# A change to a kernel

A Trainium2 kernel in raw Bass. Each change is traced through the code before it is run; then its result is given, and at the end why.

## The inputs

From the reference program:

~~~python
kernel_name = 'mk_hybrid_d1_jaxref_r8_f18a81'
~~~

The reference program's inputs, by name, type and shape:

~~~text
L0_attn_a_hidden_states: float32 [1, 2048, 256]
L0_attn_a_Wq_idx: float32 [256, 256]
L0_attn_a_bq_idx: float32 [256]
L0_attn_a_Wk_idx: float32 [256, 256]
L0_attn_a_bk_idx: float32 [256]
L0_attn_a_idx_w: float32 [4]
L0_attn_a_w_ctrl: float32 [256]
L0_attn_a_b_ctrl: float32 []
L0_attn_a_Wq: float32 [256, 3072]
L0_attn_a_W_dkv: float32 [256, 128]
L0_attn_a_kv_norm_w: float32 [64]
L0_attn_a_W_ukv: float32 [64, 4096]
L0_attn_a_Wo: float32 [2048, 256]
L0_attn_b_w_dkv: float32 [128, 256]
L0_attn_b_w_q: float32 [256, 256]
L0_attn_b_w_uk: float32 [256, 128]
L0_attn_b_w_uv: float32 [256, 128]
L0_attn_b_w_o: float32 [256, 256]
L0_ffn_gate_w: float32 [256, 8]
L0_ffn_w1: float32 [8, 256, 224]
L0_ffn_w2: float32 [8, 224, 256]
L0_ffn_w3: float32 [8, 256, 224]
L0_ffn_sw1: float32 [256, 224]
L0_ffn_sw2: float32 [224, 256]
L0_ffn_sw3: float32 [256, 224]
L0_ffn_expert_bias: float32 [8]
~~~

## The kernel

This version passes the check below. Parts that the changes do not touch are left out, as marked.

~~~python
from contextlib import ExitStack
import concourse.bass as bass
from concourse import mybir
F32 = mybir.dt.float32
F32R = mybir.dt.float32r
BF16 = mybir.dt.bfloat16
U32 = mybir.dt.uint32
I32 = mybir.dt.int32
ALU = mybir.AluOpType
ACT = mybir.ActivationFunctionType
AX = mybir.AxisListType
P = 128
S = 2048
D = 256
NT = S // P
KC = D // P
CH = 512
NCH = S // CH
LN_EPS = 1e-5
NEG = -1.0e9
HA, DN, DR, DV, RANK = 16, 128, 64, 128, 64
HALF = DR // 2
# ... lines 23 to 29 stand in the diff
SLOPE = 0.0625
KVB = 128
SCALE_B = float(DHB) ** -0.5
R_LO, R_HI2, R_ALIBI, R_MAX = 16, 32, 48, 49
HIDE = -1.0e30
# ... lines 35 to 50 left out
class Chain:
    def __init__(self, eng, sem):
        self.eng, self.sem, self.n = eng, sem, 0
    def step(self, ins):
        ins.then_inc(self.sem, 1)
        self.n += 1
    def wait(self, back=0):
        self.eng.wait_ge(self.sem, self.n - back if back else self.n)
class Phase(ExitStack):
# ... lines 60 to 62 left out
    def sb(self, name, shape, dt=F32):
        return self.enter_context(self.nc.sbuf_tensor(f"{self.tag}_{name}", shape, dt))
    def sem(self, name):
        self.used.append(self.enter_context(self.nc.semaphore(f"{self.tag}_{name}")))
# ... lines 67 to 75 left out
def layernorm(nc, tag, x, xT, bank, ident, mean, rstd, keep=None, gate_w=None, gate_in=None, logits=None, load=None):
    DEEP = 4
    with Phase(nc, tag) as phase:
        sb, sem = phase.sb, phase.sem
# ... lines 80 to 83 left out
        xn = [sb(f"xn{p}", [P, D]) for p in range(DEEP)] if keep is None else []
# ... lines 85 to 95 left out
        def normal(t):
            return xn[t % DEEP][:] if keep is None else keep[:, t, :]
        with nc.Block() as block:
# ... lines 99 to 103 left out
            def _(dve):
# ... lines 105 to 124 left out
                for t in range(NT):
                    if keep is None and t >= DEEP:
# ... lines 127 to 179 left out
def index_mask(nc, arg, x, xT, psum, bank, const, bias, bias_at, q_rows):
    with Phase(nc, "ix") as phase:
        sb, sem = phase.sb, phase.sem
# ... lines 183 to 195 left out
        with Phase(nc, "ixp") as inner:
# ... lines 197 to 215 left out
            with nc.Block() as block:
# ... lines 217 to 232 left out
                def _(pe):
                    pe.wait_ge(loaded, LOADS * 16)
                    for n in range(HI * NCH):
                        h, c = divmod(n, NCH)
# ... lines 237 to 248 left out
                def _(act):
                    act.wait_ge(loaded, LOADS * 16)
                    for n in range(HI * NCH):
                        h, c = divmod(n, NCH)
# ... lines 253 to 258 left out
                def _(dve):
                    chain = Chain(dve, dve_step)
                    dve.wait_ge(loaded, LOADS * 16)
                    for k in range(KC):
                        chain.step(nc.vector.tensor_copy(ctrl_wide[:, k, :], ctrl[:, k:k + 1].to_broadcast([P, P])))
                    chain.wait()
                    nc.vector.tensor_reduce(pooled[:], xT[:], AX.X, ALU.add).then_inc(pooled_ready, 1)
                    for n in range(HI * NCH):
                        h, c = divmod(n, NCH)
# ... lines 268 to 314 left out
def index_scores(nc, tag, g, xT, psum, w_q, b_q, q_stack, k_stack, k_lo, q_alone, relu, weight, scores, high, low):
# ... lines 316 to 319 left out
    def pair(h):
        return psum[:, h * WIDE:(h + 1) * WIDE]
    with Phase(nc, tag) as phase:
# ... lines 323 to 331 left out
        with nc.Block() as block:
# ... lines 333 to 350 left out
            def _(pe):
                for n in range(HI * QC):
                    c, h = divmod(n, HI)
                    for k in range(KC):
                        last = nc.tensor.matmul(pair(h)[:, c * CH:(c + 1) * CH], w_q[:, k, h, :, :].rearrange("p a d -> p (a d)"),
# ... lines 356 to 359 left out
                for u in range(UNITS):
                    t, half = divmod(u, HALVES)
                    if half == 0:
                        pe.wait_ge(staged, 2 * (t + 1))
                    for h in range(HI):
# ... lines 365 to 368 left out
                        for part, (queries, keys) in enumerate(((q_stack[:, h, t * P:(t + 1) * P], k_stack[:, h, :]),
                                                                (q_alone[t % 2][:, h, :], k_lo[:, h // 2, :]))):
                            for c in range(2):
                                cols = slice(half * WIDE + c * CH, half * WIDE + (c + 1) * CH)
                                last = nc.tensor.matmul(pair(h)[:, c * CH:(c + 1) * CH], queries, keys[:, cols],
# ... lines 374 to 376 left out
            def _(act):
                for n in range(HI * QC):
                    c, h = divmod(n, HI)
                    act.wait_ge(projected, n + 1)
                    nc.scalar.activation(q_stack[:, h, c * CH:(c + 1) * CH], pair(h)[:, c * CH:(c + 1) * CH], ACT.Identity,
                                         bias=b_q[:, h:h + 1]).then_inc(high_done, 1)
                for u in range(UNITS):
                    for h in range(HI):
# ... lines 385 to 387 left out
                        nc.scalar.activation(relu[:, h, :], pair(h), ACT.Relu).then_inc(relu_done, 1)
            @block.vector
            def _(dve):
                for n in range(HI * QC):
                    c, h = divmod(n, HI)
                    rows, cols = low(h), slice(c * CH, (c + 1) * CH)
                    dve.wait_ge(high_done, n + 1)
                    nc.vector.scalar_tensor_tensor(out=q_stack[rows, h, cols], in0=pair(h)[rows, c * CH:(c + 1) * CH],
                                                   scalar=b_q[rows, h:h + 1], in1=q_stack[rows, h, cols].bitcast(F32),
                                                   op0=ALU.add, op1=ALU.subtract).then_inc(low_done, 1)
                for u in range(UNITS):
                    t, half = divmod(u, HALVES)
# ... lines 400 to 408 left out
def index_threshold(nc, tag, g, arg, xT, bank, const, scores, kth, masked, junk_act, row, flag, aim, shift, places, best,
# ... lines 410 to 431 left out
    with Phase(nc, tag) as phase:
# ... lines 433 to 457 left out
        with nc.Block() as block:
            @block.sync
            def _(sp):
# ... lines 461 to 467 left out
                for n, name in enumerate(("cos_q", "sin_q", "neg_sin_q")):
                    sp.dma_start(rope[:, n], arg[name]).then_inc(rope_in, 16)
                for n in range(2 * PAIRS):
                    t, i = divmod(n, 2)
# ... lines 472 to 476 left out
            def _(pool):
                pool.wait_ge(rope_in, 3 * 16)
                for n in range(PAIRS):
                    cos = rope[:, 0, n, :].unsqueeze(1).unsqueeze(1).to_broadcast([P, HEADS, 2, HALF])
                    sin, neg_sin = (rope[:, m, n, :].unsqueeze(1).to_broadcast([P, HEADS, HALF]) for m in (1, 2))
# ... lines 482 to 561 left out
            def _(pe):
                pe.wait_ge(absorb_in, 2 * 16)
                for n in range(HG * KC):
                    h, c = divmod(n, KC)
# ... lines 566 to 592 left out
            def _(dve):
# ... lines 594 to 602 left out
                    one.step(tensor(at["step"], at["high"], at["low"], ALU.subtract))
# ... lines 604 to 611 left out
                    step(tensor(at["step"], at["at_lo"], at["at_hi"], ALU.subtract))
# ... lines 613 to 623 left out
                    step(tensor(at["step"], at["hi"], at["lo"], ALU.subtract))
                    wait()
                    step(tensor(at["step"], at["step"], at["part"], ALU.mult))
# ... lines 627 to 697 left out
                before = chain.n
                with dve.Fori(0, PROBES - 1) as r:
                    chain.n = r * PROBE_STEPS + before
                    count(r)
                    probe(first=False)
                chain.n = before + (PROBES - 1) * PROBE_STEPS
# ... lines 704 to 717 left out
                step(tensor(pick[:], places[:].unsqueeze(1).to_broadcast(wide), row["rank"][:].unsqueeze(2).to_broadcast(wide),
# ... lines 719 to 767 left out
def prepare_a(nc, arg, x, xT, bank, const, k_hi, k_lo, c_stack, w_out, nowhere):
    with Phase(nc, "pa") as phase:
        sb, sem = phase.sb, phase.sem
# ... lines 771 to 801 left out
        with nc.Block() as block:
# ... lines 803 to 847 left out
            def _(act):
# ... lines 849 to 866 left out
                nc.scalar.activation(nowhere[:], bank[5][:, 0:D], ACT.Copy)
            @block.vector
            def _(dve):
# ... lines 870 to 888 left out
                chain.step(nc.vector.tensor_tensor(sq[:], raw[:, :, 0:RANK],
                                                   rms[:].unsqueeze(2).to_broadcast([P, NT, RANK]), ALU.mult))
                chain.wait()
                nc.vector.tensor_tensor(keys[:, :, 0:RANK], sq[:],
                                        norm_w[:].unsqueeze(1).to_broadcast([P, NT, RANK]), ALU.mult).then_inc(keys_ready, 1)
# ... lines 894 to 901 left out
def attention_a(nc, arg, x, xT, bank, const, k_hi, k_lo, c_stack, bias, w_out, nowhere, q_rows):
    NG = HA // GH
    chunks = [(t + 4) // 4 for t in range(NT)]
    QB = [GH * sum(chunks[:t]) for t in range(NT + 1)]
    TB = [t * (t + 1) // 2 for t in range(NT + 1)]
    QN, TN = QB[NT], TB[NT]
    RING = 4
    DEEP = 4
    SUMS = 4
    with Phase(nc, "aa") as phase:
        sb, sem = phase.sb, phase.sem
# ... lines 913 to 918 left out
        pt_lo = [sb(f"pt_lo{n}", [P, GH * P], F32R) for n in range(RING)]
        out_t = sb("out_t", [P, GH * P])
        y_out = [sb(f"y_out{p}", [P, 2 * D]) for p in range(GH // 2)]
        chunk_max = [sb(f"chunk_max{p}", [P, GH, NCH]) for p in range(2)]
        neg_max = [sb(f"neg_max{p}", [P, GH]) for p in range(SUMS)]
        total = [sb(f"total{p}", [P, GH]) for p in range(SUMS)]
        inv = [sb(f"inv{p}", [P, GH]) for p in range(SUMS)]
        filled = [sb(f"filled{p}", [P, GH]) for p in range(2)]
        empty = [sb(f"empty{p}", [P, 1]) for p in range(2)]
        no_key = sb("no_key", [P, 1])
        twice = sb("twice", [P, GH])
        spread = sb("spread", [P, D])
        q_in = [sem(f"q_in{p}") for p in range(DEEP)]
        q_hi_done = sem("q_hi_done")
        q_lo_done = sem("q_lo_done")
        scores_ready = sem("scores_ready")
# ... lines 935 to 944 left out
        inv_done = sem("inv_done")
# ... lines 946 to 948 left out
        spread_done = sem("spread_done")
        x_added = sem("x_added")
        emptied = sem("emptied")
        no_key_set = sem("no_key_set")
# ... lines 953 to 986 stand in the diff
                def load(i, t):
                    g = i * NT + t
                    sp.wait_ge(q_lo_done, g + 1)
                    at = slice(g, g + 1) if isinstance(g, int) else bass.ds(g, 1)
                    sp.dma_start(q_row[t % DEEP][:], q_rows[at].rearrange("a p n -> p (a n)")).then_inc(q_in[t % DEEP], 16)
                with sp.Fori(0, NG) as i:
# ... lines 993 to 995 left out
            def _(pool):
                def split_queries(i, t):
                    pool.wait_ge(q_hi_done, i * NT + t + 1)
                    nc.gpsimd.tensor_tensor(q_lo[t % 2][:], q_row[t % DEEP][:], q_hi[t % 2][:].bitcast(F32),
                                            ALU.subtract).then_inc(q_lo_done, 1)
                def clear_empty(i, t):
                    g = i * NT + t
                    pool.wait_ge(total_turned, g + 1 + SUMS)
                    nc.gpsimd.tensor_tensor(twice[:], neg_max[t % SUMS][:], neg_max[t % SUMS][:], ALU.add)
                    nc.gpsimd.tensor_scalar(filled[t % 2][:], neg_max[t % SUMS][:], no_key[:, 0:1], None,
                                            ALU.is_lt).then_inc(filled_done, 1)
                    if isinstance(i, int):
                        nc.gpsimd.tensor_scalar(empty[t % 2][:], neg_max[t % SUMS][:, 0:1], no_key[:, 0:1], None,
                                                ALU.is_ge).then_inc(emptied, 1)
                    pool.wait_ge(filled_done, g + 1)
                    nc.gpsimd.tensor_tensor(inv[t % SUMS][:], inv[t % SUMS][:], filled[t % 2][:], ALU.mult).then_inc(inv_done, 1)
                def add(i, t, pair):
                    g = i * NT + t
                    if isinstance(i, int) and pair == 0:
                        pool.wait_ge(emptied, t + 1)
                        if t:
                            pool.wait_ge(nowhere_added, t)
                        nc.gpsimd.tensor_tensor(spread[:], nowhere[:], empty[t % 2][:].to_broadcast([P, D]),
                                                ALU.mult).then_inc(spread_done, 1)
                        pool.wait_ge(spread_done, t + 1)
                        pool.wait_ge(x_added, g * GH + 4 * GH)
                        nc.gpsimd.tensor_tensor(x[:, t, :], spread[:], x[:, t, :], ALU.add).then_inc(nowhere_added, 1)
                        pool.wait_ge(nowhere_added, t + 1)
                    pool.wait_ge(y_taken, (g + SUMS) * (GH // 2) + pair + 1)
                    for h in range(2 * pair, 2 * pair + 2):
                        pool.wait_ge(x_added, g * GH + h + 4 * GH)
                        nc.gpsimd.tensor_tensor(x[:, t, :], y_out[pair][:, h % 2 * D:(h % 2 + 1) * D], x[:, t, :],
                                                ALU.add).then_inc(x_added, 1)
                def before():
                    pool.sem_inc(q_lo_done, DEEP)
                    pool.sem_inc(x_added, 4 * GH)
                    pool.sem_inc(inv_done, SUMS)
                    for t in range(2):
# ... lines 1034 to 1050 stand in the diff
                    g, n = i * NT + t, i * QN + QB[t] + h * chunks[t] + c
                    w = min(CH, (t + 1) * P - c * CH)
                    if h == 0 and c == 0:
                        pe.wait_ge(q_lo_done, g + 1 + DEEP)
                    pe.wait_ge(scores_out, n + 1)
                    out = score_bank[(QB[t] + h * chunks[t] + c) % 2]
                    cols, head = slice(c * CH, c * CH + w), slice(h * P, (h + 1) * P)
                    nc.tensor.matmul(out[:, 0:w], q_hi[t % 2][:, head], k_hi[:, cols], start=True, stop=False)
                    nc.tensor.matmul(out[:, 0:w], q_hi[t % 2][:, head], k_lo[:, cols], start=False, stop=False)
                    nc.tensor.matmul(out[:, 0:w], q_lo[t % 2][:, head], k_hi[:, cols], start=False,
                                     stop=True).then_inc(scores_ready, 1)
                def turn(i, t, j):
                    g, n = i * NT + t, i * TN + TB[t] + j
                    if j == 0:
                        pe.wait_ge(exp_done, g * GH + GH)
                    pe.wait_ge(pt_lo_done, n + 1)
                    for h in range(GH):
                        last = nc.tensor.transpose(turn_bank[(TB[t] + j) % RING][:, h * P:(h + 1) * P],
                                                   prob[t % 2][h][:, j * P:(j + 1) * P], const["ident"][:])
                    last.then_inc(turned, 1)
                def weigh(i, t, j):
                    g, n = i * NT + t, i * TN + TB[t] + j
                    out, ring = out_bank, (TB[t] + j) % RING
                    pe.wait_ge(pt_lo_done, n + 1 + RING)
                    if j == 0:
                        pe.wait_ge(kept, g + 1)
                    nc.tensor.matmul(out[:], c_stack[:, j, :], pt_hi[ring][:], start=j == 0, stop=j == t,
                                     skip_group_check=True)
                    nc.tensor.matmul(out[0:RANK, :], c_stack[:, j, 0:RANK], pt_lo[ring][:], start=False, stop=j == t,
                                     skip_group_check=True).then_inc(pv_done, 1)
                def leave(i, t, pair):
                    g = i * NT + t
                    pe.wait_ge(kept, g + 1 + 1)
                    pe.wait_ge(y_taken, (g + SUMS) * (GH // 2) + pair)
                    for h in range(2 * pair, 2 * pair + 2):
                        head = i * GH + h
                        last = nc.tensor.matmul(y_bank[:, h % 2 * D:(h % 2 + 1) * D], out_t[:, h * P:(h + 1) * P],
                                                w_out[:, head if isinstance(head, int) else bass.ds(head, 1), :],
                                                start=True, stop=True)
                    last.then_inc(y_ready, 1)
                def before():
                    pe.sem_inc(turned, TN)
                    pe.sem_inc(pv_done, RING)
                    pe.sem_inc(y_ready, GH // 2)
# ... lines 1095 to 1114 stand in the diff
                    act.wait_ge(q_in[t % DEEP], (i * (NT // DEEP) + t // DEEP + 1) * 16)
                    act.wait_ge(scores_ready, i * QN + (QB[t - 1] if t else QB[NT - 1] - QN) + QN)
                    nc.scalar.activation(q_hi[t % 2][:], q_row[t % DEEP][:], ACT.Copy).then_inc(q_hi_done, 1)
                def exponentials(i, t, h):
                    g, L = i * NT + t, (t + 1) * P
                    act.wait_ge(max_ready, g * GH + h + 1)
                    if h == 0:
                        act.wait_ge(total_turned, g + 1)
                    nc.scalar.activation(prob[t % 2][h][:, 0:L], prob[t % 2][h][:, 0:L], ACT.Exp,
                                         bias=neg_max[t % SUMS][:, h:h + 1],
                                         accum_out=total[t % SUMS][:, h:h + 1]).then_inc(exp_done, 1)
                def split_turned(i, t, j):
                    n = i * TN + TB[t] + j
                    act.wait_ge(turned, n + 1 + TN)
                    act.wait_ge(pv_done, n + 1)
                    nc.scalar.activation(pt_hi[(TB[t] + j) % RING][:], turn_bank[(TB[t] + j) % RING], ACT.Copy).then_inc(pt_hi_done, 1)
                def keep(i, t):
                    g = i * NT + t
                    act.wait_ge(pv_done, i * TN + TB[t + 1] + RING)
                    act.wait_ge(y_ready, (g + 1) * (GH // 2))
                    nc.scalar.activation(out_t[:], out_bank, ACT.Copy).then_inc(kept, 1)
                def take_out(i, t, pair):
                    g = i * NT + t
                    act.wait_ge(y_ready, (g + 1) * (GH // 2) + pair + 1)
                    act.wait_ge(x_added, (g - 1) * GH + 2 * pair + 2 + 4 * GH)
                    if pair == 0:
                        act.wait_ge(inv_done, g + 1 + SUMS)
                    for h in range(2 * pair, 2 * pair + 2):
                        half = slice(h % 2 * D, (h % 2 + 1) * D)
                        last = nc.scalar.activation(y_out[pair][:, half], y_bank[:, half], ACT.Copy,
                                                    scale=inv[t % SUMS][:, h:h + 1])
                    last.then_inc(y_taken, 1)
                def before():
                    act.sem_inc(kept, 1)
                    act.sem_inc(y_taken, SUMS * GH // 2)
                    for t in range(2):
# ... lines 1151 to 1171 stand in the diff
                    g, n = i * NT + t, i * QN + QB[t] + h * chunks[t] + c
                    w = min(CH, (t + 1) * P - c * CH)
                    if h == 0 and c == 0:
                        dve.wait_ge(inv_done, g + 1)
                        dve.wait_ge(turned, i * TN + (TB[t - 1] if t else TB[NT - 1] - TN) + TN)
                    dve.wait_ge(scores_ready, n + 1 + QN)
                    dve.sem_inc(take_go, 1)
                    nc.vector.tensor_tensor_reduce(prob[t % 2][h][:, c * CH:c * CH + w],
                                                   score_bank[(QB[t] + h * chunks[t] + c) % 2][:, 0:w],
                                                   bias[:, TRI[t] + c * CH:TRI[t] + c * CH + w], 1.0, -BIG, ALU.add, ALU.max,
                                                   chunk_max[t % 2][:, h, c:c + 1]).then_inc(scores_out, 1)
                    if c == chunks[t] - 1:
                        dve.wait_ge(scores_out, n + 1 + 2)
                        nc.vector.tensor_reduce(neg_max[t % SUMS][:, h:h + 1], chunk_max[t % 2][:, h, 0:c + 1], AX.X, ALU.max,
                                                negate=True).then_inc(max_ready, 1)
                def split_turned(i, t, j):
                    n = i * TN + TB[t] + j
                    ring = (TB[t] + j) % RING
                    dve.wait_ge(pt_hi_done, n + 1)
                    nc.vector.tensor_tensor(pt_lo[ring][:], turn_bank[(TB[t] + j) % RING], pt_hi[ring][:].bitcast(F32),
                                            ALU.subtract).then_inc(pt_lo_done, 1)
                def invert(i, t):
                    g = i * NT + t
                    dve.wait_ge(exp_done, g * GH + GH)
                    dve.wait_ge(y_taken, (g + 1) * (GH // 2))
                    nc.vector.reciprocal(inv[t % SUMS][:], total[t % SUMS][:]).then_inc(total_turned, 1)
                def before():
                    dve.sem_inc(scores_out, 2)
                    dve.sem_inc(pt_lo_done, RING)
# ... lines 1201 to 1214 stand in the diff
        w_dkv = sb("w_dkv", [P, KC, KVB])
        w_q = sb("w_q", [P, KC, D])
        w_uk = sb("w_uk", [P, D])
        w_uv = sb("w_uv", [P, D])
# ... lines 1219 to 1227 left out
        FIRST_Q, FIRST_K, FIRST_V, ALL = NCH, NCH + KC * NCH, NCH + 2 * KC * NCH, NCH + 2 * KC * NCH + NT // 2
        with nc.Block() as block:
# ... lines 1230 to 1245 left out
            def _(pe):
                pe.wait_ge(loaded, 4 * 16)
                for n in range(ALL):
# ... lines 1249 to 1257 left out
                    elif n < FIRST_K:
                        m, c = divmod(n - FIRST_Q, NCH)
# ... lines 1260 to 1262 left out
                    elif n < FIRST_V:
                        m, c = divmod(n - FIRST_K, NCH)
# ... lines 1265 to 1274 left out
            def _(act):
                for n in range(ALL):
# ... lines 1277 to 1280 left out
                    elif n < FIRST_V:
                        m, c = divmod((n - FIRST_Q) % (KC * NCH), NCH)
# ... lines 1283 to 1290 left out
            def _(dve):
                for n in range(FIRST_Q, FIRST_V):
                    m, c = divmod((n - FIRST_Q) % (KC * NCH), NCH)
# ... lines 1294 to 1299 left out
def attention_b(nc, arg, x, xT, psum, bank, const, stash, values):
    GB = 4
    NG = HB // GB
    DEEP, LATE = 4, 5
# ... lines 1304 to 1309 left out
    ALL = NG * NQ
    EVENTS = NG * NCH
    def order():
        steps = []
        def scores(m):
            return [("s", m, h) for h in (1, 0, 3, 2)] if m < ALL else []
        def turns(m):
            return [("turn", m // NQ * NCH + ENDS.index(m % NQ))] if 0 <= m < ALL and m % NQ in ENDS else []
        for m in range(LEAD):
            steps += scores(m) + turns(m - 1)
        for i in range(ALL + 3):
            fresh = scores(i + LEAD)
            for h in range(GB):
                if i < ALL:
                    steps.append(("t", i, h))
                steps += fresh[h:h + 1]
            if 1 <= i <= ALL:
                steps += [("weigh", i - 1, h) for h in range(GB)]
                if (i - 1) % NQ in ENDS:
                    steps.append(("keep", (i - 1) // NQ * NCH + ENDS.index((i - 1) % NQ)))
            steps += turns(i + LEAD - 1)
            if i >= 2 and (i - 2) % NQ in ENDS and (i - 2) // NQ < NG:
                steps.append(("flip", (i - 2) // NQ * NCH + ENDS.index((i - 2) % NQ)))
        return steps
    STEPS = order()
    SLOT = {what: n for n, what in enumerate(w for w in STEPS if w[0] in ("t", "turn", "flip"))}
    PIECE = {what: n for n, what in enumerate(w for w in STEPS if w[0] == "s")}
    SLOTS_USED, PAIRS = len(SLOT), len(PIECE) // 2
    with Phase(nc, "ab") as phase:
        sb, sem = phase.sb, phase.sem
        q_stack = [[sb(f"q_stack{p}{n}", [P, S], F32R) for n in range(2)] for p in range(2)]
        k_stack = [[sb(f"k_stack{p}{n}", [P, S], F32R) for n in range(2)] for p in range(2)]
        after = sb("after", [P, 2, 2, P], BF16)
# ... lines 1343 to 1347 left out
        neg_max = [sb(f"neg_max{p}", [4 * GB, P], F32R) for p in range(2)]
# ... lines 1349 to 1351 left out
        inv = [sb(f"inv{p}", [P, HB, 1]) for p in range(DEEP)]
# ... lines 1353 to 1368 left out
        inv_done = sem("inv_done")
# ... lines 1370 to 1381 left out
        with nc.Block() as block:
            @block.sync
            def _(sp):
# ... lines 1385 to 1400 left out
                for g in range(2, NG):
                    stage(g)
            @block.gpsimd
            def _(pool):
                pool.wait_ge(same_loaded, 16)
                for p in range(2):
                    for n in range(2):
                        for half in range(2):
                            for which, stack in enumerate((q_stack, k_stack)):
# ... lines 1410 to 1412 left out
                for e in range(EVENTS):
                    g, c = divmod(e, NCH)
                    pool.wait_ge(t_taken, SLOT[("turn", e)] + 1)
                    for h in range(GB):
                        at = base(h) + R_MAX
                        nc.gpsimd.dma_start(q_stack[g % 2][h // 2][at:at + 1, c * CH:(c + 1) * CH].bitcast(F32),
                                            neg_max[e % 2][4 * h:4 * h + 4, :].bitcast(F32)).then_inc(max_in[e % 2], 16)
            @block.tensor
            def _(pe):
                def score(m, h):
# ... lines 1423 to 1438 left out
                def turn_max(e):
                    slot = SLOT[("turn", e)]
# ... lines 1441 to 1463 left out
                def weigh(i, h):
                    g, (c, kb) = i // NQ, T_QUADS[i % NQ]
                    e, q0 = g * NCH + c, max(c * CH, kb * P)
                    w = (c + 1) * CH - q0
                    pe.wait_ge(t_taken, SLOT[("t", i, h)] + 1)
                    if kb == 0 and h == 0 and e >= 1:
                        pe.wait_ge(kept, e)
                    at = q0 - c * CH
                    last = nc.tensor.matmul(o_bank[32 * h:32 * h + DHB + 1, at:at + w], values[:, g * GB + h, kb, :],
                                            prob[i % 2][h][:, 0:w], start=kb == 0, stop=kb == 4 * c + 3,
                                            skip_group_check=True)
                    if h == GB - 1:
                        last.then_inc(pv_done, 1)
# ... lines 1477 to 1494 left out
                for what in STEPS:
                    if what[0] == "s":
                        score(*what[1:])
                    elif what[0] == "t":
                        transposed_score(*what[1:])
                    elif what[0] == "turn":
                        turn_max(what[1])
                    elif what[0] == "weigh":
                        weigh(*what[1:])
                    elif what[0] == "flip":
# ... lines 1505 to 1520 left out
            def _(act):
# ... lines 1522 to 1528 left out
                def negate(e):
                    slot = SLOT[("turn", e)]
# ... lines 1531 to 1533 left out
                    nc.scalar.activation(neg_max[e % 2][:], t_bank[slot % RING][0:4 * GB, 0:P], ACT.Copy,
                                         scale=-1.0).then_inc(t_taken, 1)
                def keep(e):
                    g, c = divmod(e, NCH)
                    act.wait_ge(pv_done, g * NQ + ENDS[c] + 1)
                    if e >= 2:
                        act.wait_ge(t_ready, SLOT[("flip", e - 2)] + 1)
                    nc.scalar.activation(o_rows[e % 2][:], o_bank, ACT.Copy).then_inc(kept, 1)
                def store_sums(e):
                    (g, c), slot = divmod(e, NCH), SLOT[("flip", e)]
# ... lines 1544 to 1548 left out
                for what in STEPS:
                    if what[0] == "t":
                        exponential(*what[1:])
                    elif what[0] == "turn":
                        negate(what[1])
                    elif what[0] == "keep":
                        keep(what[1])
                    elif what[0] == "flip":
# ... lines 1557 to 1564 left out
            def _(dve):
# ... lines 1566 to 1569 left out
                def maxima(m, h):
                    (t, part), piece = S_QUADS[m % NQ], PIECE[("s", m, h)]
                    pair, at = piece // 2, 4 * h + t % 4
# ... lines 1573 to 1575 left out
                    nc.vector.tensor_reduce(part_max[e % 2][:, at:at + 5:4, part], s_pair[pair % 2][:, :, 0:w],
                                            AX.X, ALU.max).then_inc(s_used, 1)
                    if m % NQ in ENDS and h == 2:
                        dve.wait_ge(s_used, pair + 1)
                        if e >= 2:
                            dve.wait_ge(t_ready, SLOT[("turn", e - 2)] + 1)
# ... lines 1582 to 1587 left out
                for t in range(NT + LATE):
                    p = t % DEEP
                    if t < NT:
                        nc.vector.reciprocal(inv[p][:], o_sums[:, t, :, DHB:]).then_inc(inv_done, 1)
# ... lines 1592 to 1595 left out
                    if t < NT:
                        dve.wait_ge(inv_done, t + 1)
                        if t >= DEEP:
                            dve.wait_ge(o_turned, t - DEEP + 1)
                        nc.vector.tensor_tensor(o[p].rearrange("p (h d) -> p h d", d=DHB), o_sums[:, t, :, 0:DHB],
                                                inv[p][:].to_broadcast([P, HB, DHB]), ALU.mult).then_inc(o_done, 1)
def experts(nc, tag, x, xT, xn, bank, const, router, w13, w2, shared_in, routed_in, rows, done, store=None):
    gate_w, prior, before, number, lane, code, trash = (router[name] for name in (
        "gate_w", "prior", "before", "number", "lane", "code", "trash"))
    ALL = NT + SLOTS
    DEEP = 4
# ... lines 1607 to 1609 left out
    with Phase(nc, tag) as phase:
        sb, sem = phase.sb, phase.sem
# ... lines 1612 to 1674 left out
        def routed_walk(eng, step):
            for n in range(8):
                step(NT // 4 + n // 4, n % 4, NT + n)
            with eng.Fori(NT // 4 + 2, ALL // 4) as i:
# ... lines 1679 to 1682 left out
        def there(like, lag, first=0, last=ALL):
            return first <= like - lag < last
        with nc.Block() as block:
# ... lines 1686 to 1723 left out
            def _(pe):
# ... lines 1725 to 1734 left out
                def count():
                    pe.wait_ge(chosen_done, 1)
                    nc.tensor.matmul(within, before[:], chosen[:].rearrange("p t e -> p (t e)"),
# ... lines 1738 to 1740 left out
                def invert(m):
                    pe.wait_ge(tagged_done, 2 * (m + 1))
                    for t in range(NT):
                        last = nc.tensor.matmul(bank[7][:, 0:2 * SLOTS], in_lane[:, m, t, :],
                                                tagged[:, m, t, :, :].rearrange("p a j -> p (a j)"),
                                                start=m == 0 and t == 0, stop=m == TOPK - 1 and t == NT - 1)
                    last.then_inc(inverted, 1)
# ... lines 1748 to 1769 left out
                def turn(n, tile):
                    pe.wait_ge(h_done, tile + 1 + 2)
                    pe.wait_ge(h_t_done, tile + 1)
                    for c in range(2):
                        last = nc.tensor.transpose(turn_bank[n % 2][0:HH, c * P:(c + 1) * P],
                                                   h[n % 2][:, c * HH:(c + 1) * HH], const["ident"][:])
                    last.then_inc(turned, 1)
# ... lines 1777 to 1784 left out
                def step(i, n, like):
                    tile = i * 4 + n
                    if there(like, 0, NT):
                        flip(i, n, tile)
                    if there(like, 1):
                        up(n + 1, tile - 1, like - 1)
                    if there(like, 2):
                        turn(n, tile - 2)
                    if there(like, 3):
                        down(n + 1, tile - 3, like - 3)
# ... lines 1795 to 1802 left out
                for tile in range(NT):
# ... lines 1804 to 1806 left out
                    for m in range(TOPK):
                        if tile == INVERT_AFTER[m]:
                            invert(m)
# ... lines 1810 to 1812 left out
            def _(act):
                act.sem_inc(h_t_done, 2)
                def step(i, n, like):
                    tile = i * 4 + n
                    if there(like, 0, NT):
# ... lines 1818 to 1821 left out
                    if there(like, 1):
# ... lines 1823 to 1826 left out
                        elif isinstance(i, int):
# ... lines 1828 to 1832 left out
                    if there(like, 2):
# ... lines 1834 to 1844 left out
            def _(dve):
# ... lines 1846 to 1849 left out
                def tile_step(i, n, like):
                    tile = i * 4 + n
                    if there(like, 1):
# ... lines 1853 to 1862 left out
                    if there(like, 3):
                        take(i + (n - 3) // 4, (n - 3) % 4, tile - 3, like - 3 < NT)
                def take(i, n, tile, shared):
                    y = y_bank[n % 2][:, 0:D]
                    dve.wait_ge(down_done, tile + 1 + 2)
                    if shared:
                        nc.vector.tensor_tensor(x[:, tile, :], x[:, tile, :], y, ALU.add).then_inc(y_taken, 1)
                    else:
                        if not isinstance(i, int) or i > NT // 4:
                            dve.wait_ge(stored[n], (i - NT // 4) * 16)
                        nc.vector.tensor_copy(rows_out[n][:], y).then_inc(y_taken, 1)
# ... lines 1874 to 1884 left out
                def spread(m):
                    flat = [P, NT, SLOTS]
                    step(tensor(in_tile[:, m], number[:].unsqueeze(1).to_broadcast(flat),
                                tile_of[:, m, :].unsqueeze(2).to_broadcast(flat), ALU.is_equal))
                    wait()
                    step(tensor(tagged[:, m, :, 0, :], in_tile[:, m], code[:, m, :].unsqueeze(2).to_broadcast(flat), ALU.mult))
                    tensor(tagged[:, m, :, 1, :], in_tile[:, m], gate[:, m, :].unsqueeze(2).to_broadcast(flat),
                           ALU.mult).then_inc(tagged_done, 1)
                def lanes(m):
                    flat = [P, NT, P]
                    tensor(in_lane[:, m], lane[:].unsqueeze(1).to_broadcast(flat),
                           slot[:, m, :].unsqueeze(2).to_broadcast(flat), ALU.is_equal).then_inc(tagged_done, 1)
# ... lines 1897 to 1900 left out
                tensor(prob[:], logits, top[:].unsqueeze(2).to_broadcast(wide), ALU.subtract).then_inc(shifted, 1)
# ... lines 1902 to 1906 left out
                step(tensor(prob[:], prob[:], top[:].unsqueeze(2).to_broadcast(wide), ALU.mult))
                wait()
                step(tensor(biased[:], prob[:], prior[:].unsqueeze(1).to_broadcast(wide), ALU.add))
                wait()
                shared(0)
                for e in range(E):
                    one = biased[:, :, e:e + 1]
                    n = e + 1
                    step(tensor(better[:, e, :, 0:n], one.to_broadcast([P, NT, n]), biased[:, :, 0:n], ALU.is_gt))
                    if n < E:
                        step(tensor(better[:, e, :, n:E], one.to_broadcast([P, NT, E - n]), biased[:, :, n:E], ALU.is_ge))
# ... lines 1918 to 1944 left out
                end, next_end = ends
                for far in (1, 2, 4):
                    step(tensor(next_end[:, far:], end[:, far:], end[:, :E - far], ALU.add))
                    step(copy(next_end[:, :far], end[:, :far]))
                    wait()
                    end, next_end = next_end, end
                shared(5)
                step(tensor(tiles[:], end[:], tiles[:], ALU.subtract))
# ... lines 1953 to 1957 left out
                step(tensor(place[:], place[:], tiles[:].unsqueeze(1).to_broadcast(wide), ALU.add))
# ... lines 1959 to 1973 left out
                spread(0)
# ... lines 1975 to 1977 left out
                spread(1)
# ... lines 1979 to 1982 left out
                step(tensor(passed[:], number[:].unsqueeze(2).to_broadcast(shape), end[:].unsqueeze(1).to_broadcast(shape), ALU.is_ge))
# ... lines 1984 to 2011 left out
def program(nc, arg, out):
    with ExitStack() as ctx:
        def sb(name, shape, dt=F32, scope=None):
            return (scope or ctx).enter_context(nc.sbuf_tensor(name, shape, dt))
# ... lines 2016 to 2041 left out
        with ExitStack() as a:
# ... lines 2043 to 2050 left out
            nowhere = sb("nowhere", [P, D], F32, a)
            prepare_a(nc, arg, x, xT, bank, const, k_hi, k_lo, c_stack, w_out, nowhere)
            attention_a(nc, arg, x, xT, bank, const, k_hi, k_lo, c_stack, bias, w_out, nowhere, q_rows)
        w13 = sb("w13", [P, KC, EE, 2 * HID])
        w2 = sb("w2", [HH, 2, EE, D])
        def router_tiles(tag, f):
            tile = {name: sb(f"{tag}_{name}", shape, F32, f) for name, shape in (
                ("gate_w", [P, KC, E]), ("prior", [P, E]), ("before", [P, P]), ("number", [P, SLOTS]), ("lane", [P, P]),
                ("code", [P, TOPK, NT]), ("trash", [P, SLOTS]))}
            return tile
        def load_router(sp, router, router_in):
            sp.dma_start(router["gate_w"][:], arg["gate_w"].rearrange("(c p) e -> p c e", p=P)).then_inc(router_in, 16)
            sp.dma_start(router["prior"][:], arg["expert_bias"].partition_broadcast(P)).then_inc(router_in, 16)
            sp.dma_start(router["before"][:], arg["before"]).then_inc(router_in, 16)
# ... lines 2065 to 2141 left out
    after = np.stack([np.where(col > row, HIDE, 0.0), np.where(row > col, HIDE, 0.0)])
# ... lines 2143 to 2157 left out
~~~

## The check

Each version is built for the chip and then run in the instruction-level simulator with its race detector on. The run must end, and the outputs must be finite and agree with the reference within bounds. A version can fail by a data race, a semaphore race, a deadlock, NaN or inf, wrong values, a read of memory that it has not written, or a refusal by the build. The simulator fills memory that was never written with NaN and refuses most reads of bytes that still belong to an earlier tile.

## Change 1, to the kernel above

~~~diff
--- before.py
+++ after.py
@@ -23,7 +23,7 @@
 HI, DI = 4, 64
 RMS_EPS = 1e-6
 GH = 4
-LAG, SPLIT_AT, SCORES_BY, Y_AT = 3, 0.4, 0.75, (0.1, 0.3)
+LAG, SPLIT_AT, SCORES_FROM, SCORES_BY, Y_AT, INVERT_AT = 3, 0.4, 0.5, 2.5, (1.1, 2.1), 0.9
 SCALE_A = 1.0 / float(DN + DR) ** 0.5
 HB = 16
 DHB = D // HB
@@ -953,34 +953,37 @@
         nowhere_added = sem("nowhere_added")
         score_bank, turn_bank, out_bank = bank[0:2], bank[2:2 + RING], bank[6]
         y_bank = bank[7]
-        def plan(t, left, scored, split):
+        def events(last):
             todo = []
-            for j in range(t + 1):
-                todo.append((j / (t + 1), ("turn", j)))
-                todo.append(((j + LAG) / (t + 1) + 2e-6, ("weigh", j)))
-            if left:
-                todo += [(Y_AT[pair], ("y", pair)) for pair in range(GH // 2)]
-            if scored:
-                n = GH * chunks[(t + 1) % NT]
-                for k in range(n):
-                    todo.append(((k + 0.5) / n * SCORES_BY, ("score", *divmod(k, chunks[(t + 1) % NT]))))
-            if split:
-                todo.append((SPLIT_AT, ("split",)))
+            for t in range(NT):
+                for j in range(t + 1):
+                    todo.append((TB[t] + j, ("turn", t, j)))
+                    todo.append((TB[t] + j + LAG + 2e-6, ("weigh", t, j)))
+                end = TB[t] + t + LAG
+                todo.append((end + 3e-6, ("keep", t)))
+                todo.append((TB[t] + INVERT_AT, ("invert", t)))
+                todo += [(end + Y_AT[pair] if t < NT - 1 else TN + NT, ("y", t, pair)) for pair in range(GH // 2)]
+                if not last or t + 1 < NT:
+                    n = GH * chunks[(t + 1) % NT]
+                    span = max(0.1, t + 1 + SCORES_FROM - SCORES_BY)
+                    for k in range(n):
+                        todo.append((TB[t] - SCORES_FROM + (k + 0.5) / n * span,
+                                     ("score", t + 1, *divmod(k, chunks[(t + 1) % NT]))))
+                if not last or t + 2 < NT:
+                    todo.append((TB[t] + SPLIT_AT * (t + 1), ("split", t + 2)))
             return [what for _, what in sorted(todo, key=lambda one: one[0])]
         def behind(steps, lags):
-            mine = [(n + lags[what[0]], n, what) for n, what in enumerate(steps) if what[0] in lags]
+            begun = {what[1]: n for n, what in enumerate(steps) if what[0] == "turn" and what[2] == 0}
+            mine = [(min(n + lags[what[0]], begun.get(what[1], len(steps)) - 0.5) if what[0] == "score" else n + lags[what[0]],
+                     n, what) for n, what in enumerate(steps) if what[0] in lags]
             return [what for _, _, what in sorted(mine)]
-        def walk(eng, before, step, finish):
-            def passes(i, last):
-                for t in range(NT):
-                    ahead = [(i + (t + n) // NT, (t + n) % NT) for n in (1, 2)]
-                    there = [not last or t + n < NT for n in (1, 2)]
-                    step(i, t, ahead, plan(t, t > 0, *there))
-                finish(i)
+        def at(i, t):
+            return i + t // NT, t % NT
+        def walk(eng, before, run):
             before()
             with eng.Fori(0, NG - 1) as i:
-                passes(i, False)
-            passes(NG - 1, True)
+                run(i, events(False))
+            run(NG - 1, events(True))
         with nc.Block() as block:
             @block.sync
             def _(sp):
@@ -1034,17 +1037,15 @@
                         split_queries(0, t)
                     nc.gpsimd.memset(no_key[:], -0.5 * NEG).then_inc(no_key_set, 1)
                     pool.wait_ge(no_key_set, 1)
-                def step(i, t, ahead, steps):
-                    clear_empty(i, t)
-                    for what in behind(steps, {"split": 0, "y": 2}):
+                def run(i, steps):
+                    for what in behind(steps, {"split": 0, "invert": 1, "y": 2}):
                         if what[0] == "split":
-                            split_queries(*ahead[1])
+                            split_queries(*at(i, what[1]))
+                        elif what[0] == "invert":
+                            clear_empty(i, what[1])
                         else:
-                            add(i, t - 1, what[1])
-                def finish(i):
-                    for pair in range(GH // 2):
-                        add(i, NT - 1, pair)
-                walk(pool, before, step, finish)
+                            add(i, *what[1:])
+                walk(pool, before, run)
             @block.tensor
             def _(pe):
                 def score(i, t, h, c):
@@ -1095,20 +1096,17 @@
                     pe.sem_inc(scores_ready, QN)
                     for h in range(GH):
                         score(0, 0, h, 0)
-                def step(i, t, ahead, steps):
+                def run(i, steps):
                     for what in steps:
                         if what[0] == "score":
-                            score(*ahead[0], *what[1:])
+                            score(*at(i, what[1]), *what[2:])
                         elif what[0] == "turn":
-                            turn(i, t, what[1])
+                            turn(i, *what[1:])
                         elif what[0] == "weigh":
-                            weigh(i, t, what[1])
+                            weigh(i, *what[1:])
                         elif what[0] == "y":
-                            leave(i, t - 1, what[1])
-                def finish(i):
-                    for pair in range(GH // 2):
-                        leave(i, NT - 1, pair)
-                walk(pe, before, step, finish)
+                            leave(i, *what[1:])
+                walk(pe, before, run)
             @block.scalar
             def _(act):
                 def split_queries(i, t):
@@ -1151,21 +1149,19 @@
                         split_queries(0, t)
                     for h in range(GH):
                         exponentials(0, 0, h)
-                def step(i, t, ahead, steps):
-                    for what in behind(steps, {"split": 0, "score": 4, "turn": 0, "y": 2}):
+                def run(i, steps):
+                    for what in behind(steps, {"split": 0, "score": 4, "turn": 0, "keep": 0, "y": 2}):
                         if what[0] == "split":
-                            split_queries(*ahead[1])
+                            split_queries(*at(i, what[1]))
                         elif what[0] == "turn":
-                            split_turned(i, t, what[1])
+                            split_turned(i, *what[1:])
+                        elif what[0] == "keep":
+                            keep(i, what[1])
                         elif what[0] == "y":
-                            take_out(i, t - 1, what[1])
-                        elif what[2] == chunks[ahead[0][1]] - 1:
-                            exponentials(*ahead[0], what[1])
-                    keep(i, t)
-                def finish(i):
-                    for pair in range(GH // 2):
-                        take_out(i, NT - 1, pair)
-                walk(act, before, step, finish)
+                            take_out(i, *what[1:])
+                        elif what[3] == chunks[what[1] % NT] - 1:
+                            exponentials(*at(i, what[1]), what[2])
+                walk(act, before, run)
             @block.vector
             def _(dve):
                 def take(i, t, h, c):
@@ -1201,14 +1197,15 @@
                     dve.sem_inc(total_turned, SUMS)
                     for h in range(GH):
                         take(0, 0, h, 0)
-                def step(i, t, ahead, steps):
-                    invert(i, t)
-                    for what in behind(steps, {"score": 0, "turn": 3}):
+                def run(i, steps):
+                    for what in behind(steps, {"score": 0, "turn": 3, "invert": 0}):
                         if what[0] == "score":
-                            take(*ahead[0], *what[1:])
+                            take(*at(i, what[1]), *what[2:])
+                        elif what[0] == "turn":
+                            split_turned(i, *what[1:])
                         else:
-                            split_turned(i, t, what[1])
-                walk(dve, before, step, lambda i: None)
+                            invert(i, what[1])
+                walk(dve, before, run)
 def prepare_b(nc, arg, xT, bank, stash, values):
     with Phase(nc, "pb") as phase:
         sb, sem = phase.sb, phase.sem
~~~

### Trace

1. The diff by hunk.
- Constants: `SCORES_FROM` and `INVERT_AT` are new; `SCORES_BY` and `Y_AT` change.
- `plan` becomes `events(last)`, one sorted list per pass over 16 tiles. `behind` caps the lag of scores, and `walk` calls `run`.
- Pool: `clear_empty` moves from the head of each tile to the "invert" event with lag 1; `add` follows "y" with lag 2. Touches `empty`, `filled`, `inv`, `x`.
- PE: the same calls with tile numbers from events; touches banks 0 to 7.
- ACT: `keep` becomes an event; touches `out_t`, `prob`, `y_out`.
- DVE: `invert` becomes an event; touches `total`, `inv`.

2. Positions. TB = 0, 1, 3, 6, 10. Turn (t, j) is at TB[t]+j and weigh is 3 later. Scores of tile t+1 start at TB[t]-0.5 over a span max(0.1, t-1). Invert is at TB[t]+0.9. With end = TB[t]+t+3, y is at end+1.1 and end+2.1. For tile 0: end 3, y at 4.1 and 5.1. For tile 1: end 5, y at 6.1 and 7.1.

3. Do scores overwrite `prob[t % 2]` too early? `take` for tile t+1 waits for `turned` of tiles up to t-1. The last of these turns is at TB[t]-1, ahead of TB[t]-0.5 on PE. For tile 0 of the next pass the wait is i*TN+TB[15], the turns through tile 14, while scores 16 begin at 119.5, after turn 119. The line `dve.wait_ge(turned, ...)` closes this, with no cycle.

4. Are exponentials ready before the first turn? `begun` caps the ACT key half a step before turn (t+1, 0), and PE waits `exp_done >= g*GH+GH`. Scores of tile 1 end at -0.4, and tile 2's lie between 0.5 and 0.6, before turn 1. For tile 16 the cap is the list's end, so the exponentials fall before the next pass begins. Good.

5. Are the queries split in time? Split t+2 is at TB[t]+0.4(t+1), and scores t+2 start at TB[t]+t+0.5. At t=0 that is 0.4 against 0.5. ACT's wait covers scores of tiles up to t, all earlier on PE. `q_lo_done` guards the score's reads.

6. Can `keep` deadlock with `leave`? `keep(1)` is at 5.000003 and waits `y_ready >= 4` in pass 0, thus for leave (0, 1) at 5.1. That leave waits `y_taken >= 9`, so take_out (0, 0). Its ACT key is the index of 4.1 plus 2; turn (2, 2) at 5.0 and weigh (1, 1) at 5.000002 lie between, so its key is no later than that of `keep(1)`, and a tie sorts by n. Nothing on PE between 5.000003 and 5.1 needs a later ACT step: scores 4 begin at 5.5 and turn (3, 0) is at 6. The cycle does not form. For t >= 2 the ends are at least 3 apart, more than 2.1. At 152 the final leaves follow `keep(15)`.

7. The accumulator bank: weigh (1, 0) at 4.000002 waits `kept >= 2`, satisfied by `keep(0)` at 3.000003. The old out_t is protected by the `y_ready` wait. Bank 6 is not read and written at once.

8. `total`, `inv` and `neg_max` have 4 slots. Invert of tile 4 at 10.9 needs take_out of tile 0 near 5.1; take of tile 4 near 5.6 needs clear_empty 0 near 0.9. Both precede. In the wrap, invert 3 needs take_out 15 of the previous pass, which is at that list's end. These rings hold.

9. `empty` has only two slots: `empty = [sb(f"empty{p}", [P, 1]) for p in range(2)]`. Does its writer two tiles later stay behind its reader? Writer: `clear_empty(t+2)` at TB[t+2]+0.9 = TB[t]+2t+3.9. Reader: `add(t, 0)` at TB[t]+t+4.1. For t=0 this is 3.9 against 4.1. Pool keys are index+1 for the first and index+2 for the second, so the write for tile 2 is issued first, in the last pass where `isinstance(i, int)` holds.
For t=1 it is 6.9 against 6.1, with scores 6.125 to 6.875 between, so the read is first. Only tile 0 is hit.

10. What waits stand between? `clear_empty(2)` issues filled with `filled_done`, then writes `empty[0]` with `emptied` (its third increment), then waits `filled_done >= g+1`, which does not cover that later write of `empty[0]`, and issues the `inv` multiply. Then `add(i, 0, 0)` does `pool.wait_ge(emptied, t + 1)`, that is >= 1, already met by tile 0. With t=0 there is no `nowhere_added` wait. `spread` then reads `empty[0]`. The needed value is 3, and none of the waits covers it; no split lies between 3.9 and 4.1 (splits are at 1.8 and 4.2).

11. Is same-engine order enough? The Trainium skill's GPSIMD page says consecutive Pool instructions are no barrier between cores, a hazard for partitions written by a different core; this read stays in its own partitions. The page gives no completion guarantee that a later Pool read sees the earlier write. The kernel itself puts completion waits after Pool producers (`spread_done`, `nowhere_added`, `filled_done`), which suggests the detector wants them. So the write of `empty[0]` and the read in `spread` are unordered.

12. The values, were it ordered: tile 0's `spread` would use tile 2's no-key flags. Rows of tile 0 without a key would lose their `nowhere` term, which is wrong when such rows exist; the mask lines that decide it are left out.

13. Remaining: `filled[t % 2]` is consumed inside `clear_empty`, so its reuse does not shift. `x_added` counts in `add` stay in tile order. No new operand types or space are added.

14. Weighing: the slot overrun in `empty` is certain in the issue order of the last pass. It would be met first as an unordered write and read of `empty[0]`, with wrong tile 0 values as the second face, should the detector accept Pool's order. The forecast is a data race.

Verdict before the run: it fails with a data race (chance of passing: 12 in 100).

### Result

The version failed with a data race.

~~~text
RaceCondition: Single-core race (core 0)
READ(aa_empty0) without proper synchronization with prior op WRITE(aa_empty0) which is Pool instruction #576, but this READ is only synchronized with Pool instructions through #575.
Prior Instruction I-5587 :  PL TensorScalarPtr out=[dt.float32@aa_empty0_set:[[1, 128], [1, 1]]] in=[dt.float32@aa_neg_max2_set:[[4, 128], [1, 1]], dt.float32@aa_no_key_set:[[1, 128], [1, 1]]] op0=AluOpType.is_ge reverse0=False op1=AluOpType.bypass reverse1=False apply_transpose=False is_tensor_scalar_addr=False is_scalar_tensor_tensor=False is_tensor_tensor_scan=False negate_second_output=False  update:S[aa_emptied]++1
Current Instruction I-5593 :  PL TensorTensor wait:S[aa_emptied]>=1 out=[dt.float32@aa_spread_set:[[256, 128], [1, 256]]] in=[dt.float32@nowhere_set:[[256, 128], [1, 256]], dt.float32@aa_empty0_set:[[1, 128], [0, 256]]] op=AluOpType.mult  update:S[aa_spread_done]++1
~~~

## Trying a fix

Steps 9 and 10 found this fault. The message's `aa_empty0` write, Pool #576, is tile 2's `is_ge` (input `aa_neg_max2`); the read is tile 0's `spread`, whose `emptied` >= 1 counts tile 0 only. The cover through #575 fits the `filled_done` wait. A third slot separates the tiles without moving work.

~~~diff
--- before.py
+++ after.py
@@ -925,5 +925,5 @@
         inv = [sb(f"inv{p}", [P, GH]) for p in range(SUMS)]
         filled = [sb(f"filled{p}", [P, GH]) for p in range(2)]
-        empty = [sb(f"empty{p}", [P, 1]) for p in range(2)]
+        empty = [sb(f"empty{p}", [P, 1]) for p in range(3)]
         no_key = sb("no_key", [P, 1])
         twice = sb("twice", [P, GH])
@@ -1009,5 +1009,5 @@
                                             ALU.is_lt).then_inc(filled_done, 1)
                     if isinstance(i, int):
-                        nc.gpsimd.tensor_scalar(empty[t % 2][:], neg_max[t % SUMS][:, 0:1], no_key[:, 0:1], None,
+                        nc.gpsimd.tensor_scalar(empty[t % 3][:], neg_max[t % SUMS][:, 0:1], no_key[:, 0:1], None,
                                                 ALU.is_ge).then_inc(emptied, 1)
                     pool.wait_ge(filled_done, g + 1)
@@ -1019,5 +1019,5 @@
                         if t:
                             pool.wait_ge(nowhere_added, t)
-                        nc.gpsimd.tensor_tensor(spread[:], nowhere[:], empty[t % 2][:].to_broadcast([P, D]),
+                        nc.gpsimd.tensor_tensor(spread[:], nowhere[:], empty[t % 3][:].to_broadcast([P, D]),
                                                 ALU.mult).then_inc(spread_done, 1)
                         pool.wait_ge(spread_done, t + 1)
~~~

The next writer of tile t's slot is tile t+3, at TB[t]+3t+6.9, behind its reader at TB[t]+t+4.1, and Pool waits for `spread_done` after that read. `emptied` >= t+1 then covers the only write that matters, and tile 2's flags go elsewhere. No count or order changes. One more [P, 1] tensor is a small space risk; the greater risk is a fault later in the last pass that this race hid. Chance of passing: 85 in 100.

The patched version passed the check.

The run confirms that three `empty` slots clear the reported race and that the extra [P, 1] tensor fits; no later fault in the last pass showed. It was not run on a chip. The patch cures the fault: it gives tile 2's flags another slot, adds no wait and takes back no part of the change. The cost is that one tensor.

## Why change 1 failed

A ring slot may be refilled only after the last read of what it holds, and a wait or an explicit drain must put the reader behind the write that filled it. The message shows that the detector checks a read against the write before it between two Pool instructions as well.

Before the change, `clear_empty(i, t)` headed step t and the adds of tile t-1 came later in the same step, or in `finish` for the last tile, so each read came ahead of the slot's next writer and two slots sufficed.

A chip is exposed too, by the code: tile 0's flags are overwritten before use. Numbers change only where the two tiles' flags differ.

The trace in hindsight. Steps 9 and 10 decided it. Step 10 errs in using "no split lies between 3.9 and 4.1" for Pool order. The positions are right, but the split of tile 4 at 4.2 has lag 0 and the add lag 2, so Pool issues `split_queries` for tile 4 between the write and the read. Its wait on `q_hi_done` says nothing of `emptied`, so the finding stands. Step 11's view of what the detector wants was inferred from the kernel's own waits; the message settles it. Step 12, a second face of the same overrun, rested on left-out mask lines and stays open in its effect; it also takes for granted that tile 2's rows at the same partitions have a key, without which no term is lost. In the patched version tile 0's flags keep their slot until they are read.

To carry over. When a change moves a producer and its consumer to separate events with separate lags, list for each ring the next writer of the slot against its last reader, in the final order, and check that this writer comes after that read and that a wait or an explicit drain puts this writer behind that read, and the reader behind the write whose value it needs. A wait raised to count the next writer as well would only read the wrong tile's value in good order.
